# A change to a kernel

A Trainium2 kernel in raw Bass. Each change is traced through the code before it is run; then its result is given, and at the end why.

## The inputs

From the reference program:

~~~python
kernel_name = 'mk_xattn_ffn_d4_seqx_r8_7e9906'
~~~

The reference program's inputs, by name, type and shape:

~~~text
x: float32 [8, 128, 256]
ctx_2048: float32 [8, 128, 256]
L0_xattn_ln_w: float32 [256]
L0_xattn_ln_b: float32 [256]
L0_xattn_wq: float32 [2048, 256]
L0_xattn_wq_scale: float32 []
L0_xattn_q_in_scale: float32 [256]
L0_xattn_wqx: float32 [2048, 256]
L0_xattn_wqx_scale: float32 []
L0_xattn_qx_in_scale: float32 [256]
L0_xattn_wk: float32 [1024, 256]
L0_xattn_wk_scale: float32 []
L0_xattn_k_in_scale: float32 [256]
L0_xattn_wv: float32 [1024, 256]
L0_xattn_wv_scale: float32 []
L0_xattn_v_in_scale: float32 [256]
L0_xattn_w_kv_x: float32 [2048, 256]
L0_xattn_qln_w: float32 [128]
L0_xattn_qln_b: float32 [128]
L0_xattn_kln_w: float32 [128]
L0_xattn_kln_b: float32 [128]
L0_xattn_qxln_w: float32 [128]
L0_xattn_qxln_b: float32 [128]
L0_xattn_kxln_w: float32 [128]
L0_xattn_kxln_b: float32 [128]
L0_xattn_wproj: float32 [256, 4096]
L0_xattn_proj_w_scale: float32 []
L0_xattn_proj_in_scale: float32 []
L0_xattn_proj_smooth: float32 [4096]
L0_ffn_gate_weight: float32 [32, 256]
L0_ffn_gate_up_proj: float32 [32, 192, 256]
L0_ffn_down_proj: float32 [32, 256, 96]
L0_ffn_layer_alpha: float32 []
L1_xattn_q_w: float32 [256, 2048]
L1_xattn_q_b: float32 [2048]
L1_xattn_k_w: float32 [256, 2048]
L1_xattn_k_b: float32 [2048]
L1_xattn_v_w: float32 [256, 2048]
L1_xattn_v_b: float32 [2048]
L1_xattn_ki_w: float32 [256, 2048]
L1_xattn_ki_b: float32 [2048]
L1_xattn_vi_w: float32 [256, 2048]
L1_xattn_vi_b: float32 [2048]
L1_xattn_o_w: float32 [2048, 256]
L1_xattn_o_b: float32 [256]
L1_xattn_nq_s: float32 [2048]
L1_xattn_nkt_s: float32 [2048]
L1_xattn_nki_s: float32 [2048]
L1_ffn_Wr: float32 [256, 8]
L1_ffn_br: float32 [8]
L1_ffn_Wd: float32 [8, 256, 16]
L1_ffn_bd: float32 [8, 16]
L1_ffn_Wu: float32 [8, 16, 256]
L1_ffn_bu: float32 [8, 256]
L2_xattn_Wh: float32 [2, 128, 128]
L2_xattn_wg_w: float32 [256, 256]
L2_xattn_wo_w: float32 [256, 256]
L2_xattn_gn_gamma: float32 [256]
L2_xattn_gn_beta: float32 [256]
L2_ffn_w1: float32 [1024, 256]
L2_ffn_w2: float32 [256, 1024]
L3_xattn_Wq: float32 [256, 2048]
L3_xattn_Wk: float32 [256, 512]
L3_xattn_Wv: float32 [256, 512]
L3_xattn_Wo: float32 [2048, 256]
L3_xattn_q_norm_w: float32 [128]
L3_xattn_k_norm_w: float32 [128]
L3_ffn_gate_w: float32 [8, 256]
L3_ffn_w1: float32 [8, 256, 176]
L3_ffn_w2: float32 [8, 176, 256]
L3_ffn_w3: float32 [8, 256, 176]
L3_ffn_sw1: float32 [256, 176]
L3_ffn_sw2: float32 [176, 256]
L3_ffn_sw3: float32 [256, 176]
~~~

## The kernel

This version passes the check below. Parts that the changes do not touch are left out, as marked.

~~~python
from contextlib import ExitStack, contextmanager
import concourse.bass as bass
import numpy as np
from concourse import mybir
from concourse.alu_op_type import AluOpType as ALU
F32 = mybir.dt.float32
F32R = mybir.dt.float32r
BF16 = mybir.dt.bfloat16
U16 = mybir.dt.uint16
ACT = mybir.ActivationFunctionType
X = mybir.AxisListType.X
P = 128
TILES = 8
D = 256
KC = D // P
BANK = 512
HU = BANK // P
# ... lines 18 to 28 left out
    def sb(self, name, shape, dtype=F32):
        return self.ctx.enter_context(self.nc.sbuf_tensor(f"{self.phase}_{name}", [P] + list(shape), dtype))
    def bank(self, name):
        return self.ctx.enter_context(self.nc.psum_tensor(name, [P, BANK], F32))
    def sem(self, name):
        return self.nc.alloc_semaphore(name=name)
# ... lines 35 to 47 left out
def along(vec, n):
    return vec.unsqueeze(2).broadcast_to([P, vec.shape[1], n])
# ... lines 50 to 62 left out
    at, start = {}, 0
    for name, n in list(VECTORS.items()) + [(s, 1) for s in SCALARS]:
        at[name] = (start, n)
# ... lines 66 to 68 left out
class Resident:
    def __init__(self, mem):
        self.x = mem.sb("x", [TILES, D])
        self.ident = mem.sb("ident", [P])
        self.ones = mem.sb("ones", [P])
        self.minus_half = mem.sb("minus_half", [TILES])
        self.ident16 = mem.sb("ident16", [P], BF16)
        self.stats = mem.sb("token_stats", [TILES, 6])
        self.moments = mem.sb("token_moments", [TILES, 2])
# ... lines 78 to 80 left out
        self.cols = mem.sb("cols", [N_COLUMNS])
# ... lines 82 to 88 left out
        self.wb = mem.sb("weights_b", [8192])
        self.banks = [mem.bank(f"bank{i}") for i in range(8)]
    def col(self, name, i=0, n=1):
        start = COLUMNS[name][0] + i
        return self.cols[:, start:start + n]
def view(region, start, *shape):
    n = int(np.prod(shape))
    part = region[:, start:start + n]
    if len(shape) == 2:
        part = part.rearrange("p (a b) -> p a b", b=shape[1])
    if len(shape) == 3:
        part = part.rearrange("p (a b c) -> p a b c", b=shape[1], c=shape[2])
    return part
def token_moments(v, res, src, tiles):
    v.drain()
    for i, t in enumerate(tiles):
        v.bn_stats(res.stats[:, i, :], tile_of(src, t))
    v.drain()
    for i, t in enumerate(tiles):
        v.bn_aggr(res.moments[:, t, :], res.stats[:, i, :])
    v.drain()
# ... lines 110 to 118 left out
    def __init__(self, mem, name, per_tile, before=0):
        self.sem = mem.sem(name)
        self.per_tile, self.before = per_tile, before
# ... lines 122 to 126 left out
def layer0_attention(nc, top, res, w, before):
    PASSES, VTS = 2, 2 * TILES
    UNITS = [("k", 0), ("q", 0), ("k", 1), ("q", 1), ("v", 0), ("q", 2), ("v", 1), ("q", 3)]
    STEPS = len(UNITS)
# ... lines 131 to 136 left out
    EPS = 1e-5
    with phase_memory(nc, "l0a") as mem:
        wq = [mem.sb("wq_" + part, [KC, 2048], F32R) for part in ("high", "low")]
        wp = [mem.sb("wp_" + part, [16, D], F32R) for part in ("high", "low")]
# ... lines 141 to 148 stand in the diff
        rows = work[:, :, :].rearrange("p a (b n) -> p (a b) n", n=D)
        norm_rows = work[:, 0:2, :]
        probs = work[:, 2:4, :]
        q_t = mem.sb("q_t", [BANK])
        k_t = mem.sb("k_t", [2, BANK])
        values = mem.sb("values", [2, BANK])
        probs_t = mem.sb("probs_t", [BANK])
# ... lines 156 to 165 left out
        token_var = mem.sb("token_var", [TILES])
        token_rstd = mem.sb("token_rstd", [TILES])
        head_var = mem.sb("head_var", [2, HU])
        head_rstd = mem.sb("head_rstd", [2, HU])
        neg_max = mem.sb("neg_max", [NA, HU])
        row_sum = mem.sb("row_sum", [NA, HU])
        row_inv = mem.sb("row_inv", [NA, HU])
        inv_in = mem.sb("inv_in", [8])
        inv_smooth = mem.sb("inv_smooth", [32])
        in_scale = mem.sb("in_scale", [4, KC])
# ... lines 176 to 190 stand in the diff
        ctx_in = mem.sem("l0a_ctx_in")
        token_var_ready = mem.sem("l0a_token_var_ready")
        token_rstd_ready = mem.sem("l0a_token_rstd_ready")
        rows_ready = mem.sem("l0a_rows_ready")
        rows_turned = mem.sem("l0a_rows_turned")
        ln_ready = mem.sem("l0a_ln_ready")
        kx_ready = mem.sem("l0a_kx_ready")
        w_centred = mem.sem("l0a_w_centred")
        w_high = mem.sem("l0a_w_high")
        w_low = mem.sem("l0a_w_low")
# ... lines 201 to 235 left out
        proj_bank, turn_bank, score_bank = res.banks[0:3], res.banks[3], res.banks[4]
        probs_bank, mix_bank, out_bank = res.banks[5], res.banks[6], res.banks[7]
        def bank_of(b, i):
            return proj_bank[(b * STEPS + i) % 3]
# ... lines 240 to 245 stand in the diff
        F_TURN = [12, 13]
        f_banks = (bank_of(F_TILE, NORMED[-2]), bank_of(F_TILE, PLAIN[-1]))
        F_UP = [QUERY[-1] + 8, QUERY[-1] + 10, QUERY[-1] + 11, QUERY[-1] + 12]
        def in_tile(tile, function, due):
            def at_step(b, k):
                if b == tile:
                    function(k)
            return at_step, due
# ... lines 254 to 260 left out
        def chunk_kind(n):
            return ("q", n, 0) if n < 4 else [("v", 0, 1), ("k", 0, 1), ("v", 1, 1), ("k", 1, 1)][n - 4] if n < 8 \
                else ("q", n - 8, 1)
# ... lines 264 to 275 stand in the diff
                sp.dma_start(ctx_t[:], w["ctx_t"][b]).then_inc(ctx_in, 16)
                if b == 1:
                    sp.wait_ge(w_low, 4)
                    for k in "kv":
                        sp.dma_start(raw_kv[k], w["l0_w_" + k]).then_inc(kv_loaded[k], 16)
# ... lines 281 to 283 left out
                if b == 4:
                    sp.wait_ge(w_low, 8)
                    sp.dma_start(raw_q, w["l0_w_q"]).then_inc(q_loaded, 16)
            sp.wait_ge(w_low, 12)
            sp.wait_ge(p_low, 2 * NA)
# ... lines 289 to 307 stand in the diff
                        norm_done.wait(pe, norm_done.at(pb, NORMED.index(pi) + 1))
                    else:
                        values_done.wait(pe, values_done.at(pb, PLAIN.index(pi) + 1))
                bank = bank_of(b, i)
# ... lines 312 to 320 stand in the diff
                                       start=(c == 0), stop=(c == KC - 1))
                else:
                    quant_done.wait(pe, quant_done.at(b, WHICH[kind] + 1))
                    if (b, WHICH[kind]) in EARLY:
                        pe.wait_ge(early_done, EARLY.index((b, WHICH[kind])) + 1)
                    pe.wait_ge(w_low, (u if not core else 8 + u) + 1 if kind == "q" else 8)
                    parts = {"q": wq, "k": wk, "v": wv}[kind]
# ... lines 328 to 332 left out
            def turn(b, n):
# ... lines 334 to 384 left out
            def first_up(k):
# ... lines 386 to 394 left out
                for c in range(KC):
                    mm = pe.matmul(res.banks[2 * up + n][:], weights[:, c, n * P:(n + 1) * P], res.first_xn_t[:, c, :],
                                   start=(c == 0), stop=(c == KC - 1))
                mm.then_inc(res.first_up_made, 1)
# ... lines 399 to 451 stand in the diff
                v.drain()
                v.tensor_tensor(w_mean[:], w_mean[:], along(mean_scale[:, which, :], HU), ALU.mult)
                v.drain()
                for c in range(KC):
                    done = v.scalar_tensor_tensor(part[:, c, :, :], part[:, c, :, :], in_scale[:, which, c:c + 1],
                                                  along(w_mean[:, c, :], P), ALU.mult, ALU.subtract)
                done.then_inc(w_centred, 1)
            def low(n):
# ... lines 460 to 467 stand in the diff
                else:
                    parts, raw = (wq, raw_q) if kind == "q" else (wk, raw_kv["k"])
                    done = v.tensor_tensor(parts[1][:, :, cols], raw[:, :, cols], parts[0][:, :, cols].bitcast(F32),
                                           ALU.subtract)
                done.then_inc(w_low, 1)
            def split(value, step, n, step_free=None):
                v.drain()
                v.tensor_scalar(value, value, FP8_MAX, -FP8_MAX, ALU.min, ALU.max)
                v.drain()
                v.tensor_scalar(e16[:, 0:n].bitcast(U16), value.bitcast(U16), 0x7F80, None, ALU.bitwise_and)
                v.drain()
                if step_free:
                    step_free()
                return v.tensor_scalar(step, e16[:, 0:n], FP8_MIN_NORMAL, ROUND_3_BITS, ALU.max, ALU.mult)
# ... lines 482 to 493 left out
            def variance(b, n):
# ... lines 495 to 497 left out
                v.tensor_reduce(head_var[:, m % 2, :], squares[:], X, ALU.add).then_inc(var_ready.sem, 1)
            def normalise(b, n):
                m = b * NN + n
# ... lines 501 to 507 stand in the diff
                scored.wait(v, scored.at(b, a + 1))
                v.tensor_reduce(neg_max[:, a, :], heads(score_bank), X, ALU.max, negate=True).then_inc(max_ready.sem, 1)
            def row_inverse(b, a):
                exp_done.wait(v, exp_done.at(b, a + 1))
                v.reciprocal(row_inv[:, a, :], row_sum[:, a, :]).then_inc(inv_ready.sem, 1)
            def round_mixed(b, a):
# ... lines 514 to 516 left out
                v.tensor_tensor(y16[:].rearrange("p (h n) -> p h n", h=HU), heads(mix_bank),
                                along(inv_smooth[:, first:first + HU], P), ALU.mult).then_inc(mixed_read.sem, 1)
                split(y16[:], m16[:], BANK, lambda: cat_done.wait(v, cat_done.at(b, a))).then_inc(cat_split.sem, 1)
            def add_to_x(b, _):
# ... lines 521 to 524 left out
                if b >= TILES:
                    token_moments(v, res, res.x, [b - TILES])
            def first_rows(k):
                if k == 0:
                    v.tensor_scalar(f_var[:], res.moments[:, 0:4, 1], EPS, None, ALU.add).then_inc(f_var_ready, 1)
                    return
                v.wait_ge(f_rstd_ready, 1)
                for t in (2 * k - 2, 2 * k - 1):
# ... lines 533 to 541 stand in the diff
                centre(5 + 2 * k)
            def low_kv(k):
                low(4 + k)
            def centre_queries(k):
                centre(8 + k)
# ... lines 547 to 553 stand in the diff
                               (row_max, later(at_query, 4)), (normalise, later(at_norm, 2)),
                               (add_to_x, [at_query[-1] + 11]), (swap_low, later(at_query, 3)),
                               (round_mixed, later(at_query, 8)), (prepare, range(STEPS)), (quantise, [4, 6, 8]),
                               in_tile(KV_TILE, centre_keys, KV_CENTRE), in_tile(KV_TILE, low_kv, KV_LOW),
                               in_tile(Q_TILE, centre_queries, Q_CENTRE),
                               in_tile(EARLY_TILE, quantise_early, EARLY_QUANT),
                               in_tile(F_ROWS_TILE, first_rows, F_ROWS)])
        @block.scalar
        def _(act):
# ... lines 563 to 586 stand in the diff
                    done = act.activation(parts[0][:, :, cols], raw[:, :, cols], ACT.Copy)
                done.then_inc(w_high, 1)
            def out_high(p, a):
                act.wait_ge(p_loaded, 16 * (p + 1))
                if p == 1:
                    projected_out.wait(act, projected_out.at(LAST_X, a + 1))
                rows_of = slice(a * HU, (a + 1) * HU)
                act.activation(wp[0][:, rows_of, :], raw_p[:, rows_of, :], ACT.Copy).then_inc(p_high, 1)
            def scale_part(b, i):
                core, t = divmod(b, TILES)
                for c in range(KC):
                    at = KC * (core + i) + c
                    done = act.activation(yq16[:, (KC * i + c) * P:(KC * i + c + 1) * P], ln_t[:, c, t * P:(t + 1) * P],
# ... lines 600 to 618 left out
            def keep_values(b, n):
                projected.wait(act, projected.at(b, PLAIN[n] + 1))
                mixed.wait(act, mixed.at(b - 1, 2 * n + 2))
                act.activation(values[:, n, :], bank_of(b, PLAIN[n])[:], ACT.Copy).then_inc(values_done.sem, 1)
            def keep_turned(b, n):
                core = b // TILES
                kind, u = UNITS[NORMED[n]]
                turned.wait(act, turned.at(b, n + 1))
                if kind == "q":
                    scored.wait(act, scored.at(b, u))
                    act.activation(q_t[:], turn_bank[:], ACT.Identity, scale=q_affine[:, core, 0:1],
                                   bias=q_affine[:, core, 1:2]).then_inc(turned_out.sem, 1)
                else:
                    scored.wait(act, scored.at(b - 1, 2 * u + 2))
                    name = "kln" if core else "kxln"
                    act.activation(k_t[:, u, :], turn_bank[:], ACT.Identity, scale=res.col(f"L0_xattn_{name}_w"),
                                   bias=res.col(f"L0_xattn_{name}_b")).then_inc(turned_out.sem, 1)
            def exponentials(b, a):
# ... lines 637 to 643 stand in the diff
                done.then_inc(exp_done.sem, 1)
            def keep_probs(b, a):
                probs_turned.wait(act, probs_turned.at(b, a + 1))
                mixed.wait(act, mixed.at(b, a))
                act.activation(probs_t[:], probs_bank[:], ACT.Copy).then_inc(probs_t_ready.sem, 1)
# ... lines 649 to 655 left out
                high(4 + k)
            def swap_high(b, a):
                if b == LAST_X:
                    high(8 + a)
# ... lines 660 to 667 stand in the diff
                    pr = probs[:, a % 2, h * P:(h + 1) * P]
                    done = act.activation(pr, pr, ACT.Copy, scale=row_inv[:, a, h:h + 1])
                done.then_inc(probs_ready.sem, 1)
            def keep_first(k):
# ... lines 672 to 676 left out
            march(VTS, STEPS, [(exponentials, later(at_query, 5)), (scale_probs, later(at_query, 6)), (scale_input, [1, 3, 7]),
                               (keep_values, later(at_plain, 1)), (keep_turned, later(at_norm, 3)),
                               (prepare, range(STEPS)), (keep_probs, later(at_query, 7)), (square, at_norm),
                               in_tile(KV_TILE, high_kv, KV_HIGH),
                               in_tile(EARLY_TILE, scale_early, EARLY_SCALE),
                               (swap_high, later(at_query, 2)), (swap_out_high, later(at_query, 11)),
                               in_tile(F_TILE, keep_first, F_TURN)])
            act.activation(q_t[:, 0:1], q_t[:, 0:1], ACT.Silu)
# ... lines 685 to 692 stand in the diff
                if taken:
                    done.then_inc(taken, 1)
                g.drain()
                return g.tensor_tensor(out, stepped[:, 0:n], step, ALU.subtract)
            def quantise(b, i):
# ... lines 698 to 701 left out
                projected.wait(g, projected.at(b - 2, STEPS))
# ... lines 703 to 716 left out
            def round_mixed(b, a):
                cat_split.wait(g, cat_split.at(b, a + 1))
                projected_out.wait(g, projected_out.at(b, a - 1))
                round_to(y16[:], m16[:], cat[:, a % 2, :], BANK, mixed_taken.sem).then_inc(cat_done.sem, 1)
            def out_low(p, a, half):
                g.wait_ge(p_high, p * NA + a + 1)
                rows_of = slice(a * HU + 2 * half, a * HU + 2 * half + 2)
                done = g.tensor_tensor(wp[1][:, rows_of, :], raw_p[:, rows_of, :], wp[0][:, rows_of, :].bitcast(F32),
                                       ALU.subtract)
                if half:
                    done.then_inc(p_low, 1)
# ... lines 728 to 731 left out
            def first_rstd(_):
                g.wait_ge(f_var_ready, 1)
                g.tensor_tensor(f_rstd[:], f_var[:], res.minus_half[:, 0:4], ALU.pow).then_inc(f_rstd_ready, 1)
# ... lines 735 to 739 left out
class Gate:
    def __init__(self, mem, res, name, n, weights, norm, bank):
        self.res, self.n, self.weights, self.norm, self.bank = res, n, weights, norm, bank
# ... lines 743 to 751 left out
    def view(self):
        return self.bank[:, 0:TILES * self.n].rearrange("p (t e) -> p t e", e=self.n)
# ... lines 754 to 762 left out
    def softmax(self, v, bias=None):
# ... lines 764 to 774 left out
        v.tensor_tensor(self.logits[:], logits, along(self.row[0][:], self.n), ALU.add).then_inc(self.shifted, 1)
# ... lines 776 to 810 left out
def layer0_experts(nc, top, res, w, bias, before):
    E, NCH, INTER = 32, 24, 96
    HALVES, HALF = 2, 4 * P
# ... lines 814 to 825 left out
    LATE = 4
# ... lines 827 to 831 left out
    with phase_memory(nc, "l0f") as mem:
        xn_t = [res.first_xn_t, mem.sb("xn_t", [KC, HALF])]
        rows = mem.sb("rows", [LATE, D])
        weight = mem.sb("weight", [4, E])
# ... lines 836 to 851 left out
        rows_ready = mem.sem("l0f_rows_ready")
        rows_turned = mem.sem("l0f_rows_turned")
# ... lines 854 to 877 left out
        def _(sp):
            wide = E * 96 // PIECES
            for i in range(PIECES):
                cols = slice(i * wide, (i + 1) * wide)
                sp.dma_start(w_up[:, :, cols], w["l0_e_up"][:, :, cols]).then_inc(up_loaded[i], 16)
            before(sp)
        @block.tensor
        def _(pe):
            def turn_later(p):
                pe.wait_ge(rows_ready, 2 * p + 2)
# ... lines 888 to 895 left out
                mm.then_inc(rows_turned, 1)
# ... lines 897 to 956 left out
            for u in range(EARLY_KEYS):
                key_products(pe, res, bias.ctx_pairs[:, 0, :, :], u, res.banks[u]).then_inc(bias.keys_made, 1)
        @block.scalar
        def _(act):
            def keep_later(p):
                act.wait_ge(rows_turned, p + 1)
# ... lines 963 to 1007 left out
        def _(v):
            def token_rows(tiles):
                for t in tiles:
                    v.tensor_scalar(rows[:, t, :], res.x[:, LATE + t, :], res.moments[:, LATE + t, 0:1], rstd[:, t:t + 1],
                                    ALU.subtract, ALU.mult).then_inc(rows_ready, 1)
# ... lines 1013 to 1137 left out
        self.rows = {k: mem.sb("bias_" + k, [n])[:, :] for k, n in (("v", 16 * P), ("o", D))}
# ... lines 1139 to 1146 left out
def layer1_attention(nc, top, res, w, bias, before):
    EPS, PAIR = 1e-6, 2 * P
    PAIRS, GROUPS, NU, NA, HALF = TILES // 2, 4, 8, 8, 4 * P
    PERIODS = PAIRS + 1
    STEPS = 24
# ... lines 1152 to 1159 left out
    def later(due, n):
        return [s + n for s in due]
# ... lines 1162 to 1172 left out
    with phase_memory(nc, "l1a") as mem:
# ... lines 1174 to 1179 left out
        rows = work[:, :, :].rearrange("p a (b n) -> p (a b) n", n=D)
# ... lines 1181 to 1192 left out
        neg_max = mem.sb("neg_max", [NA, HU])
# ... lines 1194 to 1236 left out
        LATE = 4
# ... lines 1238 to 1258 left out
        def ring_count(kind, u=0):
# ... lines 1260 to 1262 left out
        def ring_bank(p, kind, u=0):
            return ring[ring_place(p, kind, u) % RING]
        def wait_ring_free(eng, p, kind, u=0):
# ... lines 1266 to 1299 left out
        def _(pe):
            def project(kind, p, u):
# ... lines 1302 to 1316 left out
                else:
                    for h in range(2):
                        col = (2 * u + h) * P
# ... lines 1320 to 1379 left out
            def project_l2_keys(p, n):
                if p < PAIRS:
                    return
                h, half = divmod(n, 2)
# ... lines 1384 to 1442 left out
        def _(v):
# ... lines 1444 to 1493 left out
            def normalise_keys(p, g):
# ... lines 1495 to 1497 left out
                for h in range(HU):
                    keys = kq_slot(k_t, p, g)[:, h, :]
                    done = v.scalar_tensor_tensor(keys, keys, norm_w[:, g * HU + h:g * HU + h + 1], k_spread,
# ... lines 1501 to 1580 left out
        def _(act):
# ... lines 1582 to 1614 left out
            def exponentials(period, j):
# ... lines 1616 to 1621 left out
                for h in range(HU):
                    done = act.activation(probs[:, j % 2, h * P:(h + 1) * P], score_bank[j % 2][:, h * P:(h + 1) * P],
# ... lines 1624 to 1702 left out
def layer3(nc, top, res, w, out):
    EPS = 1e-6
    NA, STEPS = 4, 8
    UNIT = [0, 2, 4, 6]
    NORM = [5]
    E, WIDTH, HALVES, HALF = 8, 176, 2, 4 * P
    TOTAL, RING = (E + 1) * WIDTH, 4
    CHUNKS = [(c, min(P, TOTAL - c)) for c in range(0, TOTAL, P)]
# ... lines 1711 to 1725 left out
    def later(due, n):
        return [s + n for s in due]
    with phase_memory(nc, "l3a") as mem:
        keys, values = res.l3_keys, res.l3_values
        rows = mem.sb("rows", [2, D])
# ... lines 1731 to 1736 left out
        moments = mem.sb("moments", [2, 2])
        token_var = mem.sb("token_var", [2])
        token_rstd = mem.sb("token_rstd", [2])
        q_var = mem.sb("q_var", [2, HU])
        q_scale = mem.sb("q_scale", [NA, HU])
        neg_max = mem.sb("neg_max", [2, HU])
# ... lines 1743 to 1750 left out
        weight = mem.sb("weight", [4, E + 1])
# ... lines 1752 to 1781 left out
        token_var_ready = Steady(mem, "l3a_token_var_ready", 1, 1)
        token_rstd_ready = Steady(mem, "l3a_token_rstd_ready", 1, 1)
        rows_ready = Steady(mem, "l3a_rows_ready", 1, 1)
        rows_turned = Steady(mem, "l3a_rows_turned", 1, 1)
# ... lines 1786 to 2254 left out
class TernaryWeights:
    EPS = 1e-5
    def __init__(self, mem, res):
        self.res = res
# ... lines 2259 to 2294 left out
def layer1_adapters_to_layer2(nc, top, res, w, ternary, loads, late_loads):
    E, ANNEALED = 8, 3.0 * (1.0 - 1 / 625)
# ... lines 2297 to 2300 left out
    HALVES, HALF, PAIRS, WIDE = 2, 4 * P, TILES // 2, 2 * P
    NEXT_MOMENTS, NEXT_ROWS, NEXT_XN, NEXT_KEEP = 3, 4, 5, 7
    NEXT_TURN, NEXT_PROJECT, NEXT_QUERIES = 6, [7, 11], 9
    with phase_memory(nc, "mid") as mem:
# ... lines 2305 to 2307 left out
        rows, xn_t = view(res.wa, 16384, TILES, D), view(res.wa, 22528, KC, TILES * P)
# ... lines 2309 to 2312 left out
        token_var = mem.sb("token_var", [TILES])
        token_rstd = mem.sb("token_rstd", [TILES])
# ... lines 2315 to 2322 left out
        moments = mem.sb("moments", [TILES, 2])
# ... lines 2324 to 2332 left out
        in_scale = mem.sb("in_scale", [TILES])
# ... lines 2334 to 2366 left out
        token_var_ready = mem.sem("mid_token_var_ready")
        token_rstd_ready = mem.sem("mid_token_rstd_ready")
        rows_ready = mem.sem("mid_rows_ready")
        rows_turned = mem.sem("mid_rows_turned")
# ... lines 2371 to 2443 left out
        def _(pe):
# ... lines 2445 to 2473 left out
            def project_values(n):
                h, half = value_parts[n]
# ... lines 2476 to 2576 left out
            def turn(p):
# ... lines 2578 to 2743 left out
        def _(act):
# ... lines 2745 to 2749 left out
            def keep_values(n):
                h, half = value_parts[n]
# ... lines 2752 to 2777 left out
            def norm_mix(p):
                act.wait_ge(rstd_ready, p + 1)
                for i in range(2):
                    t = 2 * p + i
                    done = act.activation(mixed[:, t, :], mix_banks[p][:, i * D:(i + 1) * D], ACT.Identity,
                                          bias=offset[:, t:t + 1], scale=rstd[:, t:t + 1])
                done.then_inc(mix_normed, 1)
            def shift(p):
# ... lines 2786 to 2788 left out
                for c in range(KC):
                    done = act.activation(gated_t[:, p % 2, c, :], turn_banks[p % 2][:, c * WIDE:(c + 1) * WIDE], ACT.Identity,
# ... lines 2791 to 2798 left out
            def gelu(t):
# ... lines 2800 to 2803 left out
                for n in range(2):
                    done = act.activation(act_rows[t % 4][:, n * BANK:(n + 1) * BANK], mix_banks[2 * (t % 2) + n][:], ACT.Gelu,
                                          scale=in_scale[:, t:t + 1])
                done.then_inc(gelu_done, 1)
            def scale_act(t):
                act.wait_ge(act_inv_ready, t + 1)
                act.activation(act_rows[t % 4], act_rows[t % 4], ACT.Identity, bias=magic[:],
                               scale=act_inv[:, t:t + 1]).then_inc(act_scaled, 1)
            def keep_act(t):
# ... lines 2813 to 2815 left out
                act.activation(act_t[:, t % 2, :], act_bank[:, :].bitcast(BF16), ACT.Copy).then_inc(act_t_ready, 1)
# ... lines 2817 to 2861 left out
        def _(v):
            def row_pair(out, scale, p):
                for t in (2 * p, 2 * p + 1):
                    done = v.tensor_scalar(out[:, t, :], res.x[:, t, :], res.moments[:, t, 0:1], scale[:, t:t + 1],
                                           ALU.subtract, ALU.mult)
                return done
            def add_pair(p):
# ... lines 2869 to 2872 left out
                pair = slice(2 * p, 2 * p + 2)
                v.tensor_scalar(token_var[:, pair], res.moments[:, pair, 1], 1e-5, None, ALU.add).then_inc(token_var_ready, 1)
            def token_rows(p):
                v.wait_ge(token_rstd_ready, p + 1)
                row_pair(rows, token_rstd, p).then_inc(rows_ready, 1)
            v.drain()
            v.tensor_scalar(f_var[:, LAST], res.moments[:, LAST, 1], 1e-5, None, ALU.add).then_inc(f_var_ready, 1)
# ... lines 2880 to 2885 left out
            v.engine_nop().then_inc(weight_ready, 1)
# ... lines 2887 to 2900 left out
            v.engine_nop().then_inc(weights_rounded, 1)
# ... lines 2902 to 2925 left out
            def add_to_x(p):
# ... lines 2927 to 2930 left out
                pair = slice(2 * p, 2 * p + 2)
                v.tensor_scalar(in_var[:, pair], res.moments[:, pair, 1], T_EPS, None, ALU.add).then_inc(in_var_ready, 1)
            def round_in(p):
                pair, tiles = slice(2 * p, 2 * p + 2), (2 * p, 2 * p + 1)
# ... lines 2935 to 2949 left out
                v.tensor_scalar(in_q[:, p % 2, :, :], in_round[:], ROUND_INT, 127.0, ALU.subtract, ALU.min).then_inc(in_q_ready, 1)
# ... lines 2951 to 2959 left out
            def finish_act(t):
# ... lines 2961 to 2964 left out
                v.tensor_scalar(act_q[:, t % 2, :], a, ROUND_INT, 127.0, ALU.subtract, ALU.min).then_inc(act_q_ready, 1)
# ... lines 2966 to 2969 left out
            def next_moments():
                token_moments(v, res, res.x, [0])
                v.tensor_scalar(next_var[:], res.moments[:, 0, 1:2], 1e-5, None, ALU.add).then_inc(next_var_ready, 1)
# ... lines 2973 to 3019 left out
        def _(g):
            g.wait_ge(f_var_ready, 1)
            g.tensor_tensor(f_rstd[:, LAST], f_var[:, LAST], res.minus_half[:, LAST], ALU.pow).then_inc(f_rstd_ready, 1)
# ... lines 3023 to 3025 left out
            for p in range(PAIRS):
                pair = slice(2 * p, 2 * p + 2)
                g.wait_ge(token_var_ready, p + 1)
                g.tensor_tensor(token_rstd[:, pair], token_var[:, pair], res.minus_half[:, pair], ALU.pow)\
                 .then_inc(token_rstd_ready, 1)
            ternary.inverse_rms(g)
            for p in range(PAIRS):
                pair = slice(2 * p, 2 * p + 2)
# ... lines 3034 to 3038 left out
            for p in range(PAIRS):
                pair = slice(2 * p, 2 * p + 2)
                g.wait_ge(in_var_ready, p + 1)
                g.tensor_tensor(in_rstd[:, pair], in_var[:, pair], res.minus_half[:, pair], ALU.pow).then_inc(in_rstd_ready, 1)
            g.wait_ge(next_var_ready, 1)
            g.tensor_tensor(next_rstd[:], next_var[:], res.minus_half[:, 0:1], ALU.pow).then_inc(next_rstd_ready, 1)
# ... lines 3045 to 3069 left out
        res = Resident(top)
        res.loaded = {n: top.sem(n + "_loaded") for n in PLACES}
        res.place = {}
        place_all(res, "b")
        res.first_xn_t, res.first_up = view(res.wb, 6400, KC, 4 * P), view(res.wb, 7424, KC, FIRST_UP * P)
# ... lines 3075 to 3079 left out
        res.wa = top.sb("weights_a", [24576])
        place_all(res, "a")
        res.l2_keys, res.f_rows = view(res.wb, 6144, 2, TILES * P), view(res.wa, 10240, TILES, D)
        res.l3_keys, res.l3_values = view(res.wa, 12288, TILES, BANK), view(res.wa, 18432, TILES, BANK)
# ... lines 3084 to 3093 left out
        res.l3_squares = top.sb("l3_squares", [HU, P + 1])
# ... lines 3095 to 3104 left out
def by_partition(matrix):
    short = -matrix.shape[0] % P
    if short:
        matrix = np.concatenate([matrix, np.zeros((short, matrix.shape[1]), matrix.dtype)])
    return matrix.reshape(-1, P, matrix.shape[1]).transpose(1, 0, 2)
def pad_rows(matrix):
    return np.concatenate([matrix, np.zeros((P - matrix.shape[0], matrix.shape[1]), matrix.dtype)])
def selector(n, width):
    return np.tile(np.repeat(np.eye(n, dtype=np.float32), width, axis=1), (3, 1))
def lay_out(i):
    a = {}
    a["x"] = i["x"].transpose(1, 0, 2)
    a["ident"] = np.eye(P, dtype=np.float32)
    a["rank"] = np.broadcast_to(np.arange(32, 0, -1, dtype=np.float32), (P, 32))
    a["ctx_t"] = i["ctx_2048"].reshape(TILES, P, KC, P).transpose(0, 3, 2, 1)
    a["columns"] = np.concatenate([i[n].reshape(-1, P).T for n in VECTORS]
                                  + [np.broadcast_to(i[n].reshape(1, 1), (P, 1)) for n in SCALARS], axis=1)
    a["ctx_pairs"] = i["ctx_2048"].reshape(TILES // 2, 2 * P, KC, P).transpose(3, 0, 2, 1)
# ... lines 3123 to 3130 stand in the diff
    a["l0_e_gate"] = by_partition(gate_up[:, :96].reshape(-1, D).T)
    a["l0_e_up"] = by_partition(gate_up[:, 96:].reshape(-1, D).T)
    a["l0_e_down"] = by_partition(i["L0_ffn_down_proj"].transpose(0, 2, 1).reshape(-1, D))
    a["l0_route"] = by_partition(i["L0_ffn_gate_weight"].T)
    a["l1_w_q"] = by_partition(i["L1_xattn_q_w"])
    a["l1_w_k"] = by_partition(i["L1_xattn_ki_w"])
# ... lines 3137 to 3182 left out
~~~

## The check

Each version is built for the chip and then run in the instruction-level simulator with its race detector on. The run must end, and the outputs must be finite and agree with the reference within bounds. A version can fail by a data race, a semaphore race, a deadlock, NaN or inf, wrong values, a read of memory that it has not written, or a refusal by the build. The simulator fills memory that was never written with NaN and refuses most reads of bytes that still belong to an earlier tile. The race detector takes semaphore waits and drains, with what follows from them, as order. Queue order serves between TensorE's matmuls and transposes, except in the row-tile case below; on another engine it does not order a compute instruction's write after an earlier compute instruction's read, whatever the distance. It also counts as data races, when nothing orders them, two engines on one PSUM bank and 32-partition quadrant, reads included; two matmuls from different row tiles of one tiling mode into one bank and quadrant; and two Pool instructions in which different Q7 cores both read or both write the same 16 partitions, the cores being counted from each operand's start partition. A wait on an engine's compute instruction covers its earlier compute instructions. Most reads of SBUF or PSUM bytes last written under another tensor's name are refused, padding included.

## Change 1, to the kernel above

~~~diff
--- before.py
+++ after.py
@@ -141,8 +141,11 @@
         wk = [mem.sb("wk_" + part, [KC, 1024], F32R) for part in ("high", "low")]
         wv = [mem.sb("wv_" + part, [KC, 1024], F32R) for part in ("high", "low")]
         wkx = mem.sb("wkx", [KC, 1024])
+        centring = mem.sb("centring", [P])
         wvx = mem.sb("wvx", [KC, 1024])
         raw_q, raw_p = view(res.wb, 0, KC, 2048), view(res.wb, 4096, 16, D)
+        raw_qx = view(res.wb, 0, 16, D)
+        raw_kx = wvx[:, :, :].rearrange("p c (h n) -> p (c h) n", n=D)
         raw_kv = {"k": view(res.wb, 0, KC, 1024), "v": view(res.wb, 2048, KC, 1024)}
         ln_t = mem.sb("ln_t", [KC, TILES * P])
         work = mem.sb("work", [4, BANK])
@@ -176,15 +179,21 @@
         mean_scale = mem.sb("mean_scale", [4, KC])
         q_affine = mem.sb("q_affine", [2, 2])
         w_mean = mem.sb("w_mean", [KC, HU])
-        kx_mean = mem.sb("kx_mean", [KC, 8])
         out_scale = mem.sb("out_scale", [1])
         f_var = mem.sb("f_var", [4])
         f_rstd = mem.sb("f_rstd", [4])
         f_rows = wkx[:, 0, :].rearrange("p (t n) -> p t n", n=D)
         cols_in = mem.sem("cols_in")
-        x_in = mem.sem("x_in")
+        x_in = [mem.sem(f"x_in{p}") for p in range(TILES // 2)]
+        kx_in = [mem.sem(f"l0a_kx_in{u}") for u in range(2)]
+        qx_in = [mem.sem(f"l0a_qx_in{u}") for u in range(4)]
+        centring_ready = mem.sem("l0a_centring_ready")
+        kx_centred = mem.sem("l0a_kx_centred")
+        qx_centred = mem.sem("l0a_qx_centred")
         ready = mem.sem("constants_ready")
         scales_ready = mem.sem("l0a_scales_ready")
+        affine_ready = mem.sem("l0a_affine_ready")
+        vx_loaded = mem.sem("l0a_vx_loaded")
         kv_loaded = {k: mem.sem(f"l0a_raw_{k}_loaded") for k in "kv"}
         q_loaded = mem.sem("l0a_raw_q_loaded")
         p_loaded = mem.sem("l0a_raw_p_loaded")
@@ -240,6 +249,10 @@
         at_norm, at_plain, at_query = NORMED, PLAIN, QUERY
         def later(due, n):
             return [s + n for s in due]
+        XPAIRS = TILES // 2
+        KX_BANKS = [res.banks[4:6], res.banks[6:8]]
+        QX_BANKS = [res.banks[4:6], res.banks[6:8], res.banks[5:7], res.banks[6:8]]
+        LN_BANKS = [res.banks[1], res.banks[2], res.banks[3], res.banks[1]]
         LAST_X = TILES - 1
         F_TILE = VTS - 1
         F_ROWS_TILE, F_ROWS = VTS - 2, [8, 11, 12]
@@ -264,12 +277,16 @@
         block = mem.ctx.enter_context(nc.Block())
         @block.sync
         def _(sp):
-            for t in range(0, TILES, 2):
-                sp.dma_start(res.x[:, t:t + 2, :], w["x"][:, t:t + 2, :]).then_inc(x_in, 16)
+            for p in range(XPAIRS):
+                sp.dma_start(res.x[:, 2 * p:2 * p + 2, :], w["x"][:, 2 * p:2 * p + 2, :]).then_inc(x_in[p], 16)
+            sp.dma_start(raw_kx[:, 0:4, :], w["l0_w_kx"][:, 0:4, :]).then_inc(kx_in[0], 16)
             sp.dma_start(ctx_t[:], w["ctx_t"][0]).then_inc(ctx_in, 16)
-            sp.dma_start(wkx[:], w["l0_w_kx"]).then_inc(kv_loaded["k"], 16)
-            sp.dma_start(raw_q, w["l0_w_qx"]).then_inc(q_loaded, 16)
-            sp.dma_start(wvx[:], w["l0_w_vx"]).then_inc(kv_loaded["v"], 16)
+            sp.dma_start(raw_qx[:, 0:4, :], w["l0_w_qx"][:, 0:4, :]).then_inc(qx_in[0], 16)
+            sp.dma_start(raw_kx[:, 4:8, :], w["l0_w_kx"][:, 4:8, :]).then_inc(kx_in[1], 16)
+            for u in range(1, 4):
+                sp.dma_start(raw_qx[:, 4 * u:4 * u + 4, :], w["l0_w_qx"][:, 4 * u:4 * u + 4, :]).then_inc(qx_in[u], 16)
+            sp.wait_ge(kx_centred, 2)
+            sp.dma_start(wvx[:], w["l0_w_vx"]).then_inc(vx_loaded, 16)
             sp.dma_start(raw_p, w["l0_w_proj_x"]).then_inc(p_loaded, 16)
             for b in range(1, TILES):
                 sp.wait_ge(projected.sem, projected.at(b - 1, PLAIN[-1] + 1))
@@ -289,19 +306,48 @@
             before(sp)
         @block.tensor
         def _(pe):
+            def turn_x(p):
+                pe.wait_ge(rows_ready, p + 1)
+                if p == 3:
+                    pe.wait_ge(ln_ready, 1)
+                for i in range(2):
+                    for c in range(KC):
+                        at = (i * KC + c) * P
+                        mm = pe.transpose(LN_BANKS[p][:, at:at + P], rows[:, 2 * p + i, c * P:(c + 1) * P], res.ident[:])
+                mm.then_inc(rows_turned, 1)
+            def centre_heads(raw, u, banks):
+                for c in range(KC):
+                    for h in range(HU):
+                        mm = pe.matmul(banks[c][:, h * P:(h + 1) * P], raw[:, u * HU + h, c * P:(c + 1) * P], centring[:],
+                                       start=True, stop=True)
+                return mm
+            def centre_kx(u):
+                pe.wait_ge(kx_in[u], 16)
+                centre_heads(raw_kx, u, KX_BANKS[u]).then_inc(kx_centred, 1)
+            def centre_qx(u):
+                pe.wait_ge(qx_in[u], 16)
+                if u < 2:
+                    pe.wait_ge(kx_ready, u + 1)
+                else:
+                    pe.wait_ge(w_low, u)
+                centre_heads(raw_qx, u, QX_BANKS[u]).then_inc(qx_centred, 1)
+            def centre_first(k):
+                centre_qx(0)
+                centre_kx(1)
+            def centre_next(k):
+                centre_qx(k + 1)
             pe.wait_ge(cols_in, 48)
-            for t in range(TILES):
-                pe.wait_ge(rows_ready, t + 1)
-                if t >= 2:
-                    pe.wait_ge(ln_ready, t - 1)
-                for c in range(KC):
-                    mm = pe.transpose(proj_bank[t % 2][:, c * P:(c + 1) * P], rows[:, t, c * P:(c + 1) * P], res.ident[:])
-                mm.then_inc(rows_turned, 1)
-            pe.wait_ge(ln_ready, TILES)
+            pe.wait_ge(centring_ready, 1)
+            turn_x(0)
+            centre_kx(0)
+            for p in range(1, XPAIRS):
+                turn_x(p)
             def project(b, i):
                 kind, u = UNITS[i]
                 core = b >= TILES
                 G = b * STEPS + i
+                if G == 1:
+                    pe.wait_ge(ln_ready, XPAIRS)
                 if G >= 3:
                     pb, pi = divmod(G - 3, STEPS)
                     if pi in NORMED:
@@ -312,9 +358,9 @@
                 if kind != "q" and not core:
                     pe.wait_ge(ctx_in, 16 * (b + 1))
                     if kind == "k":
-                        pe.wait_ge(kx_ready, 1)
+                        pe.wait_ge(kx_ready, u + 1)
                     else:
-                        pe.wait_ge(kv_loaded["v"], 16)
+                        pe.wait_ge(vx_loaded, 16)
                     weights = wkx if kind == "k" else wvx
                     for c in range(KC):
                         mm = pe.matmul(bank[:], ctx_t[:, c, :], weights[:, c, u * BANK:(u + 1) * BANK],
@@ -399,53 +445,58 @@
             march(VTS, STEPS, [(turn_probs, later(at_query, 7)), (score, later(at_query, 4)),
                                (mix, later(at_query, 8)), in_tile(F_TILE, turn_first, F_TURN),
                                in_tile(F_TILE, first_up, F_UP), (project_out, later(at_query, 11)),
-                               (turn, later(at_norm, 3)), (project, range(STEPS))])
+                               (turn, later(at_norm, 3)), (project, range(STEPS)),
+                               in_tile(0, centre_first, [0]), in_tile(0, centre_next, [1, 3, 5])])
         @block.vector
         def _(v):
             v.memset(res.ones[:], 1.0)
             v.memset(res.minus_half[:], -0.5).then_inc(ready, 1)
             for h in range(HU):
                 v.memset(squares[:, h, P:P + 1], EPS)
-            v.wait_ge(x_in, 64)
-            token_moments(v, res, res.x, range(TILES))
-            v.tensor_scalar(token_var[:], res.moments[:, :, 1], 1.0 + EPS, EPS * EPS, ALU.mult, ALU.add)\
-             .then_inc(token_var_ready, 1)
+            def x_moments(p):
+                v.wait_ge(x_in[p], 16)
+                token_moments(v, res, res.x, [2 * p, 2 * p + 1])
+                pair = slice(2 * p, 2 * p + 2)
+                v.tensor_scalar(token_var[:, pair], res.moments[:, pair, 1], 1.0 + EPS, EPS * EPS, ALU.mult, ALU.add)\
+                 .then_inc(token_var_ready, 1)
+            def x_rows(p):
+                v.wait_ge(token_rstd_ready, p + 1)
+                for t in (2 * p, 2 * p + 1):
+                    done = v.tensor_scalar(rows[:, t, :], res.x[:, t, :], res.moments[:, t, 0:1], token_rstd[:, t:t + 1],
+                                           ALU.subtract, ALU.mult)
+                done.then_inc(rows_ready, 1)
+            x_moments(0)
             v.wait_ge(cols_in, 48)
-            v.tensor_copy(res.ident16[:], res.ident[:])
+            v.tensor_scalar(centring[:], res.ident[:], 1.0 / P, None, ALU.subtract).then_inc(centring_ready, 1)
             for i, (scale, weight) in enumerate((("qx", "wqx"), ("q", "wq"), ("k", "wk"), ("v", "wv"))):
                 s = res.col(f"L0_xattn_{scale}_in_scale", 0, KC)
                 v.reciprocal(inv_in[:, KC * i:KC * (i + 1)], s)
-                v.tensor_scalar(in_scale[:, i, :], s, res.col(f"L0_xattn_{weight}_scale"), None, ALU.mult)
+                done = v.tensor_scalar(in_scale[:, i, :], s, res.col(f"L0_xattn_{weight}_scale"), None, ALU.mult)
+            done.then_inc(scales_ready, 1)
+            x_rows(0)
+            x_moments(1)
+            x_moments(2)
+            x_rows(1)
+            x_moments(3)
+            x_rows(2)
+            x_rows(3)
+            v.tensor_copy(res.ident16[:], res.ident[:])
             for p, name in enumerate(("qxln", "qln")):
                 for i, part in enumerate("wb"):
                     v.tensor_scalar(q_affine[:, p, i:i + 1], res.col(f"L0_xattn_{name}_{part}"), SCALE, None, ALU.mult)
             v.reciprocal(inv_smooth[:], res.col("L0_xattn_proj_smooth", 0, 32))
             v.tensor_tensor(out_scale[:], res.col("L0_xattn_proj_w_scale"), res.col("L0_xattn_proj_in_scale"), ALU.mult)
-            v.drain()
-            v.tensor_scalar(mean_scale[:], in_scale[:], 1.0 / P, None, ALU.mult)
-            v.engine_nop().then_inc(scales_ready, 1)
-            v.wait_ge(token_rstd_ready, 1)
-            for t in range(TILES):
-                v.tensor_scalar(rows[:, t, :], res.x[:, t, :], res.moments[:, t, 0:1], token_rstd[:, t:t + 1],
-                                ALU.subtract, ALU.mult).then_inc(rows_ready, 1)
-            v.wait_ge(kv_loaded["k"], 16)
-            kx_heads = wkx[:, :, :].rearrange("p c (h n) -> p (c h) n", n=P)
-            v.tensor_reduce(kx_mean[:].rearrange("p c h -> p (c h)"), kx_heads, X, ALU.add)
-            v.drain()
-            v.tensor_scalar(kx_mean[:], kx_mean[:], 1.0 / P, None, ALU.mult)
-            v.drain()
-            v.tensor_tensor(kx_heads, kx_heads, along(kx_mean[:].rearrange("p c h -> p (c h)"), P),
-                            ALU.subtract).then_inc(kx_ready, 1)
+            v.tensor_scalar(mean_scale[:], in_scale[:], 1.0 / P, None, ALU.mult).then_inc(affine_ready, 1)
             def centre(n):
                 kind, u, core = chunk_kind(n)
                 if kind == "v":
                     return
-                which = {("q", 0): 0, ("q", 1): 1, ("k", 1): 2}[kind, core]
+                which = {"q": 1, "k": 2}[kind]
                 if kind == "q":
-                    v.wait_ge(q_loaded, 16 * (core + 1))
+                    v.wait_ge(q_loaded, 16)
                     raw = raw_q
                 else:
-                    v.wait_ge(kv_loaded["k"], 32)
+                    v.wait_ge(kv_loaded["k"], 16)
                     raw = raw_kv["k"]
                 part = raw[:, :, u * BANK:(u + 1) * BANK].rearrange("p c (h n) -> p c h n", n=P)
                 v.tensor_reduce(w_mean[:], part, X, ALU.add)
@@ -460,8 +511,12 @@
                 kind, u, core = chunk_kind(n)
                 v.wait_ge(w_high, n + 1)
                 cols = slice(u * BANK, (u + 1) * BANK)
-                if kind == "v":
-                    v.wait_ge(kv_loaded["v"], 32)
+                if not core:
+                    for c in range(KC):
+                        done = v.scalar_tensor_tensor(wq[1][:, c, cols], QX_BANKS[u][c][:], in_scale[:, 0, c:c + 1],
+                                                      wq[0][:, c, cols].bitcast(F32), ALU.mult, ALU.subtract)
+                elif kind == "v":
+                    v.wait_ge(kv_loaded["v"], 16)
                     for c in range(KC):
                         done = v.scalar_tensor_tensor(wv[1][:, c, cols], raw_kv["v"][:, c, cols], in_scale[:, 3, c:c + 1],
                                                       wv[0][:, c, cols].bitcast(F32), ALU.mult, ALU.subtract)
@@ -501,7 +556,7 @@
                 rstd_ready.wait(v, m + 1)
                 turned.wait(v, m - 1)
                 if n in (0, 1) and b == 0:
-                    v.wait_ge(rows_turned, TILES)
+                    v.wait_ge(rows_turned, XPAIRS)
                 v.tensor_tensor(heads(norm_rows[:, m % 2, :]), heads(bank_of(b, NORMED[n])),
                                 along(head_rstd[:, m % 2, :], P), ALU.mult).then_inc(norm_done.sem, 1)
             def row_max(b, a):
@@ -533,9 +588,6 @@
                     v.tensor_scalar(f_rows[:, t, :], res.x[:, t, :], res.moments[:, t, 0:1], f_rstd[:, t:t + 1],
                                     ALU.subtract, ALU.mult).then_inc(f_rows_ready, 1)
             def prepare(b, k):
-                if b == 0 and k % 2 == 0:
-                    if k // 2 < 3:
-                        centre(k // 2 + 1)
                 if b == 0 and k % 2 == 1 and k // 2 < 3:
                     low(k // 2 + 1)
             def centre_keys(k):
@@ -547,7 +599,6 @@
             def swap_low(b, a):
                 if b == LAST_X:
                     low(8 + a)
-            centre(0)
             quantise(-1, 0)
             low(0)
             march(VTS, STEPS, [(variance, later(at_norm, 1)), (row_inverse, later(at_query, 5)),
@@ -563,24 +614,35 @@
             for name in ("ident", "columns", "rank"):
                 act.dma_start({"ident": res.ident, "columns": res.cols, "rank": res.rank}[name][:], w[name])\
                    .then_inc(cols_in, 16)
+            act.wait_ge(ready, 1)
+            act.activation(neg_max[:, 0, 0:1], res.minus_half[:, 0:1], ACT.Identity)
             act.wait_ge(cols_in, 48)
-            for t in range(TILES):
-                act.wait_ge(rows_turned, t + 1)
+            def keep_x(p):
+                act.wait_ge(rows_turned, p + 1)
                 for c in range(KC):
-                    done = act.activation(ln_t[:, c, t * P:(t + 1) * P], proj_bank[t % 2][:, c * P:(c + 1) * P],
+                    done = act.activation(ln_t[:, c, 2 * p * P:2 * (p + 1) * P].rearrange("p (i n) -> p i n", i=2),
+                                          LN_BANKS[p][:, :].rearrange("p (i c n) -> p i c n", i=2, c=KC)[:, :, c, :],
                                           ACT.Identity, scale=res.col("L0_xattn_ln_w", c), bias=res.col("L0_xattn_ln_b", c))
                 done.then_inc(ln_ready, 1)
-            act.wait_ge(scales_ready, 1)
+            def keep_kx(u):
+                act.wait_ge(kx_centred, u + 1)
+                for c in range(KC):
+                    done = act.activation(wkx[:, c, u * BANK:(u + 1) * BANK], KX_BANKS[u][c][:], ACT.Copy)
+                done.then_inc(kx_ready, 1)
             def high(n):
                 kind, u, core = chunk_kind(n)
                 cols = slice(u * BANK, (u + 1) * BANK)
-                if kind == "v":
-                    act.wait_ge(kv_loaded["v"], 32)
+                if not core:
+                    act.wait_ge(qx_centred, u + 1)
+                    for c in range(KC):
+                        done = act.activation(wq[0][:, c, cols], QX_BANKS[u][c][:], ACT.Copy, scale=in_scale[:, 0, c:c + 1])
+                elif kind == "v":
+                    act.wait_ge(kv_loaded["v"], 16)
                     for c in range(KC):
                         done = act.activation(wv[0][:, c, cols], raw_kv["v"][:, c, cols], ACT.Copy,
                                               scale=in_scale[:, 3, c:c + 1])
                 else:
-                    act.wait_ge(w_centred, n + 1 if n < 4 else 5 + (n - 4) // 2 if n < 8 else n - 1)
+                    act.wait_ge(w_centred, 1 + (n - 4) // 2 if n < 8 else n - 5)
                     if kind == "q" and core:
                         projected.wait(act, projected.at(LAST_X, QUERY[u] + 1))
                     parts, raw = (wq, raw_q) if kind == "q" else (wk, raw_kv["k"])
@@ -637,7 +699,7 @@
                 max_ready.wait(act, max_ready.at(b, a + 1))
                 probs_turned.wait(act, probs_turned.at(b, a - 1))
                 if b == 0 and a < 2:
-                    act.wait_ge(rows_turned, TILES)
+                    act.wait_ge(rows_turned, XPAIRS)
                 for h in range(HU):
                     done = act.activation(probs[:, a % 2, h * P:(h + 1) * P], score_bank[:, h * P:(h + 1) * P],
                                           ACT.Exp, bias=neg_max[:, a, h:h + 1], accum_out=row_sum[:, a, h:h + 1])
@@ -660,8 +722,15 @@
             def swap_out_high(b, a):
                 if b == LAST_X:
                     out_high(1, a)
+            keep_x(0)
+            act.wait_ge(scales_ready, 1)
             scale_input(-1, 0)
+            keep_kx(0)
+            for p in range(1, XPAIRS):
+                keep_x(p)
             high(0)
+            keep_kx(1)
+            act.wait_ge(affine_ready, 1)
             def scale_probs(b, a):
                 inv_ready.wait(act, inv_ready.at(b, a + 1))
                 for h in range(HU):
@@ -685,8 +754,11 @@
         @block.gpsimd
         def _(g):
             g.wait_ge(ready, 1)
-            g.wait_ge(token_var_ready, 1)
-            g.tensor_tensor(token_rstd[:], token_var[:], res.minus_half[:], ALU.pow).then_inc(token_rstd_ready, 1)
+            for p in range(XPAIRS):
+                pair = slice(2 * p, 2 * p + 2)
+                g.wait_ge(token_var_ready, p + 1)
+                g.tensor_tensor(token_rstd[:, pair], token_var[:, pair], res.minus_half[:, pair], ALU.pow)\
+                 .then_inc(token_rstd_ready, 1)
             def round_to(value, step, out, n, taken=None):
                 g.drain()
                 done = g.tensor_tensor(stepped[:, 0:n], value, step, ALU.add)
@@ -3123,8 +3195,9 @@
     a["l0_w_k"] = by_partition(i["L0_xattn_wk"].T)
     a["l0_w_v"] = by_partition(i["L0_xattn_wv"].T)
     a["l0_w_q"] = by_partition(i["L0_xattn_wq"].T)
-    a["l0_w_qx"] = by_partition(i["L0_xattn_wqx"].T)
-    a["l0_w_kx"], a["l0_w_vx"] = (by_partition(half.T) for half in np.split(i["L0_xattn_w_kv_x"], 2))
+    a["l0_w_qx"] = by_partition(i["L0_xattn_wqx"])
+    w_kx, w_vx = np.split(i["L0_xattn_w_kv_x"], 2)
+    a["l0_w_kx"], a["l0_w_vx"] = by_partition(w_kx), by_partition(w_vx.T)
     proj = by_partition(i["L0_xattn_wproj"].T)
     a["l0_w_proj"], a["l0_w_proj_x"] = proj[:, :16], proj[:, 16:]
     gate_up = i["L0_ffn_gate_up_proj"]
~~~

### Trace

1. The hunks in order.
   - Allocations: `centring` [P], 512 B; `raw_qx` over `res.wb`; `raw_kx` over `wvx`.
   - `kx_mean` goes, `x_in` becomes four semaphores, and `kx_in`, `qx_in`, `centring_ready`, `kx_centred`, `qx_centred`, `affine_ready`, `vx_loaded` are new.
   - Bank lists: `KX_BANKS`, `QX_BANKS` on banks 4 to 7; `LN_BANKS` on 1, 2, 3, 1.
   - SyncE: x by pairs, raw kx and qx by quarters, `wvx` behind `kx_centred`.
   - TensorE: `turn_x`, `centre_kx`, `centre_qx`; new waits in `project`.
   - March: `centre_first` at step 0, `centre_next` at 1, 3, 5 of tile 0.
   - VectorE: `x_moments`, `x_rows`, moved constants, `centre` and `low` rewritten for qx.
   - ScalarE: an early Identity, `keep_x`, `keep_kx`, `high`, and a new prelude order.
   - GpSimd: `token_rstd` by pairs. Host: qx and kx laid out untransposed.

2. Arithmetic of the centring. `by_partition(w_kx)` turns [1024, 256] into [128, 8, 256], and `wvx` viewed as (c h) n is 8 x 256, so the shapes meet. The matmul takes `raw[:, u * HU + h, c * P:(c + 1) * P]` as lhsT and ident − 1/128 as rhs. It gives W transposed minus the head mean, 128 columns at `h * P`. qx has 16 heads in 4096 words, the same span as `raw_q`. `high` multiplies by `in_scale`, and `low` subtracts high from the scaled PSUM value, with only one PSUM input. The values agree with the old formula.

3. Is `raw_kx` overwritten too early? `sp.wait_ge(kx_centred, 2)` follows both kx products, each behind its own `kx_in[u]`, so the `w_vx` load is ordered after both reads and both earlier writes. `project` of v waits `vx_loaded`. For `raw_qx`, the load at b = 1 waits `w_low` 4, which needs `qx_centred` 4. Both close.

4. PSUM banks of the transposes. `turn_x(3)` reuses bank 1 behind `ln_ready` 1. `project` G = 0 uses bank 0; G = 1 uses bank 1 and waits `ln_ready` 4; G = 2 (bank 2) and `turn` (bank 3) follow on TensorE. The four 128-column transposes fill one bank, and nothing accumulates there. Closed.

5. Banks 4 to 7. `centre_qx(0)` takes 4, 5 behind `kx_ready` 1; `centre_qx(1)` takes 6, 7 behind `kx_ready` 2; `centre_qx(2)` takes 5, 6 behind `w_low` 2; `centre_qx(3)` takes 6, 7 behind `w_low` 3. Each `low` follows its `high` through `w_high`, so both readers are finished. `score` enters bank 4 at step 5, after `w_low` 2 was met at step 3. `turn_probs` enters bank 5 at step 8 and `mix` bank 6 at step 9, after the q,3 projection's `w_low` 4. Closed.

6. Is there a cycle? TensorE runs `turn_x(0)`, `centre_kx(0)`, `turn_x(1..3)`, `project(0,0)`, `centre_qx(0)`, `centre_kx(1)`, `project(0,1)`. ScalarE runs `keep_x(0)`, `scale_input(-1, 0)`, `keep_kx(0)`, `keep_x(1..3)`, `high(0)`, `keep_kx(1)`. `project(0,0)` needs `kx_ready` 1; `high(0)` needs `qx_centred` 1, issued next; `keep_kx(1)` needs `kx_centred` 2, issued before `project(0,1)`, which needs `w_low` 1 from `low(0)`. At step 3, `centre_qx(2)` needs `low(1)` from VectorE step 1, which needs `high(1)` and `centre_qx(1)` at step 1. At step 5, `score` needs earlier kept turns, and `keep_turned` stands before `prepare` in the ScalarE list. The exact ScalarE `prepare` step is left out; steps 0, 2, 4 and 1, 3, 5 both resolve. No cycle is seen.

7. Counts. `w_centred` now counts only core chunks: n = 5 waits 1, n = 7 waits 2, n = 8 waits 3, n = 11 waits 6. `q_loaded` and `kv_loaded` at 16 match their single remaining loads. The two `rows_turned` guards become `XPAIRS`, which is 4, equal to the four increments of `turn_x`.

8. VectorE order. The `v.drain()` before `mean_scale` is removed, so is `in_scale` read unordered? `x_moments(1)` stands between and opens with `v.drain()` inside `token_moments`, so the write is ordered. `res.stats` slots 0 and 1 are reused by each pair, again behind that drain. `x_rows(p)` reads moments after the closing drain. `q_affine` reaches ScalarE by `affine_ready`. Closed.

9. Small new operands. The early Identity reads `minus_half` behind `ready`. Its write to `neg_max` precedes the first `row_max` through later ScalarE signals such as `w_high`. GpSimd touches SBUF pairs only. `keep_x` reads one bank as [2, 128] and writes [2, 128]. All are legal.

10. ScalarE reading its own output. `keep_x(0)` writes `ln_t[:, c, 0:256]`. The next lines are `act.wait_ge(scales_ready, 1)` and `scale_input(-1, 0)`, whose `scale_part` reads `ln_t[:, c, t * P:(t + 1) * P]` with t = 0, the prepared tile being b + 1. What orders the read after the write? `scales_ready` is raised by VectorE after `x_moments(0)`, `cols_in` and the scale arithmetic; it has no dependence on `ln_ready`. No drain is printed between.

11. Why was the old order sound? There ScalarE's wait for `rows_turned` 3 followed TensorE's `pe.wait_ge(ln_ready, t - 1)` with t = 2, so tile 0 was known written long before `scale_input(-1, 0)`. By the last trip `ln_ready` 6 was covered. The new sequence takes that loop apart: the first TensorE wait on `ln_ready` is in `turn_x(3)`, and ScalarE sees its result in `keep_x(3)`, after the read.

12. Does queue order suffice on ScalarE? The Trainium skill's VectorE page reports stale same-engine reads with no semaphore, including a ScalarE accumulator output used as the next op's `scale`. In-order issue is thus not visibility. Here only two activations lie between the first write and the first read, and the c = 1 write sits one before. The body of `scale_input` and the tail of `scale_part` are left out; a drain or an `ln_ready` wait there would order it, but the old code needed none.

13. Do later tiles suffer? Tile 1 is read inside the march, after ScalarE passed `high(0)`, whose `qx_centred` follows `turn_x(3)` and its `ln_ready` 1. That covers the first pair. Later pairs are covered after `project` G = 1 waits `ln_ready` 4. Only tile 0 is exposed.

14. Weighing. Banks, buffers, counts and the wait graph close. The remaining fault is the read of `ln_t` tile 0 right after ScalarE's own unfenced write, met before any projection of q. It would appear as a data race on every schedule, unless an unseen line of `scale_input` supplies the order. The forecast is a data race, with that reservation.

Verdict before the run: it fails with a data race (chance of passing: 35 in 100).

### Result

The version failed with a data race.

~~~text
RaceCondition: Single-core race (core 0)
READ(l0a_ln_t) without proper synchronization with prior op WRITE(l0a_ln_t) which is Activation instruction #5, but this READ is only synchronized with Activation instructions through #0.
Prior Instruction I-5346 : ACT Activation wait:S[l0a_rows_turned]>=1 out=[dt.float32@l0a_ln_t_set:[[2048, 128], [1, 256]]] in=[dt.float32@bank1_set:[[512, 128], [256, 2], [1, 128]], dt.float32@all_cols_set+2:[[130, 128], [1, 1]], dt.float32@all_cols_set:[[130, 128], [1, 1]], 0] func=ActivationFunctionType.Identity 
Current Instruction I-5349 : ACT Activation wait:S[l0a_scales_ready]>=1 out=[dt.bfloat16@l0a_yq16_set:[[768, 128], [1, 128]]] in=[dt.float32@l0a_ln_t_set:[[2048, 128], [1, 128]], 0, dt.float32@l0a_inv_in_set:[[8, 128], [1, 1]], 0] func=ActivationFunctionType.Copy 
~~~

## Trying a fix

Step 10 found this fault: I-5346 is the c = 0 activation of `keep_x(0)`, the WRITE at #5, and I-5349 is the read in `scale_input(-1, 0)`, synchronised only through #0. Waiting on `ln_ready` 1, raised by the c = 1 activation, covers both writes.

~~~diff
--- before.py
+++ after.py
@@ -725,4 +725,5 @@
             keep_x(0)
             act.wait_ge(scales_ready, 1)
+            act.wait_ge(ln_ready, 1)
             scale_input(-1, 0)
             keep_kx(0)
~~~

The wait counts the increment already issued by `keep_x(0)`, so it cannot form a cycle, and the later increments of `ln_ready` come after it. Tile 1 lies in the same pair; later pairs are covered by `project` at G = 1. Banks, counts and space are unchanged. The remaining risk is a second fault in left-out lines, such as the march's `prepare`, which this early stop hid. Chance of passing: 83 in 100.

The patched version passed the check.

The run confirms that `act.wait_ge(ln_ready, 1)` cures the reported race; the patched version was not run on a chip. The wait adds only the order that the read of tile 0 needs. It keeps the rest of the change. No second fault showed in the run.

## Why change 1 failed

The deciding rule is the check's: it takes waits and drains, with what follows from them, as order, and ScalarE's queue order did not serve between this write and the read so close behind it. Before the change, `pe.wait_ge(ln_ready, t - 1)` at t = 2 supplied it by way of `rows_turned` 3.

Chip harm is unclear. The Trainium skill's VectorE page treats a same-engine read-after-write as unsafe without a semaphore, but in its VectorE measurement one intervening operation removed the staleness, and here the c = 1 activation intervenes.

The trace in hindsight. Step 10 decided it, and step 11's account of the old protection recounts correctly.

Step 12 is false in "only two activations lie between the first write and the first read": `KC` is 2, so the printed lines put one between, the c = 1 write. Step 1 is false for kx in "raw kx and qx by quarters": `raw_kx` has 8 blocks and is loaded as two halves of 4, and only the 16 blocks of `raw_qx` go by quarters. The fault does not depend on it.

Steps 10, 12 and 14 left open whether the omitted body of `scale_input` supplies order; the failing run settles that it does not. Step 6 rested partly on the omitted ScalarE `prepare`; the patched version ran to its end without a deadlock.

To carry over. When a change moves a reader up close behind its writer on the same engine, find the wait or drain, direct or through another engine, that covered the write in the old order, and check that the new order still meets one before the read.
